# Row expansion by one-hot matmul: three bf16 parts replaced by a single fp32 operand, with the splitting pipeline and its semaphores removed

A Trainium2 kernel in raw Bass, reviewed for correctness before it was run.

## The reference

~~~python
import numpy as np
import jax
import jax.numpy as jnp
def _softmax(x, axis=-1):
    return jax.nn.softmax(x, axis=axis)
def _gelu(x):
    return jax.nn.gelu(x, approximate=True)
def _silu(x):
    return jax.nn.silu(x)
def _sigmoid(x):
    return jax.nn.sigmoid(x)
def _layernorm(x, axis=-1, eps=1e-05):
    m = jnp.mean(x, axis=axis, keepdims=True)
    v = jnp.var(x, axis=axis, keepdims=True)
    return (x - m) / jnp.sqrt(v + eps)
def _scatter_add(tgt, idx, src, axis=0):
    return tgt.at[idx].add(src)
def _segment_sum(src, seg, n):
    return jax.ops.segment_sum(src, seg, n)
kernel_name = 'mk_gnn_resnorm_d2_gnn_r32_97d25c'
def setup_inputs(seed: int=0):
    np.random.seed(seed)
    _w = jnp.asarray
    def _rec_inputs():
        import jax
        import jax.numpy as jnp
        _gk = jax.random.key(seed)
        x = -0.0002117 + 1 * jax.random.normal(jax.random.fold_in(_gk, 1), (3125, 256), jnp.float32)
        src = jax.random.randint(jax.random.fold_in(_gk, 2), (50000,), 0, 3125, jnp.int32)
        dst = jax.random.randint(jax.random.fold_in(_gk, 3), (50000,), 0, 3125, jnp.int32)
        _o = jnp.argsort(dst, stable=True)
        src = src[_o]
        dst = dst[_o]
        edge_weight = jax.random.uniform(jax.random.fold_in(_gk, 13), (50000,), jnp.float32, 0.0, 1)
        return (x, src, dst, edge_weight)
    x, src, dst, edge_weight = _rec_inputs()
    def _L0_gnn_setup():
        import jax, jax.numpy as jnp
        import numpy as np
        N = 3125
        E = 100000
        F_IN = 256
        F_OUT = 256
        key = jax.random.key(seed)
        k1, k2, k3, k4, k5 = jax.random.split(key, 5)
        x = jax.random.normal(k1, (N, F_IN), dtype=jnp.float32)
        edge_row = jax.random.randint(k2, (E,), 0, N, dtype=jnp.int32)
        edge_col = jax.random.randint(k3, (E,), 0, N, dtype=jnp.int32)
        edge_val = jax.random.uniform(k4, (E,), dtype=jnp.float32)
        W = jax.random.normal(k5, (2 * F_IN, F_OUT), dtype=jnp.float32) * (1.0 / np.sqrt(2 * F_IN))
        b = jnp.zeros((F_OUT,), dtype=jnp.float32)
        return {'x': x, 'edge_row': edge_row, 'edge_col': edge_col, 'edge_val': edge_val, 'W': W, 'b': b}
    _L0_gnn_all = _L0_gnn_setup()
    _L0_gnn_in = {k: v for k, v in _L0_gnn_all.items() if k in ('W', 'b')}
    del _L0_gnn_all
    def _L1_gnn_setup():
        import jax, jax.numpy as jnp
        import numpy as np
        N = 50000
        D = 256
        H = 8
        C = D // H
        E = 12500
        NEG_SLOPE = 0.2
        def _gatv2_layer(x, src, dst, Wl, Wr, att, b):
            n = x.shape[0]
            xl = (x @ Wl).reshape(n, H, C)
            xr = (x @ Wr).reshape(n, H, C)
            e = jax.nn.leaky_relu(xl[src] + xr[dst], NEG_SLOPE)
            score = jnp.einsum('ehc,hc->eh', e, att)
            smax = jax.ops.segment_max(score, dst, num_segments=n)
            ex = jnp.exp(score - smax[dst])
            denom = jax.ops.segment_sum(ex, dst, num_segments=n)
            alpha = ex / jnp.maximum(denom[dst], 1e-16)
            out = jax.ops.segment_sum(alpha[:, :, None] * xl[src], dst, num_segments=n)
            return out.reshape(n, H * C) + b
        key = jax.random.key(seed)
        ks = jax.random.split(key, 12)
        inp = {'edge_index': jax.random.randint(ks[0], (2, E), 0, N, dtype=jnp.int64) if jax.config.jax_enable_x64 else jax.random.randint(ks[0], (2, E), 0, N), 'node_embedding': jax.random.normal(ks[1], (N, D), jnp.float32) * 0.1}
        for i in range(2):
            inp[f'Wl{i}'] = jax.random.normal(ks[2 + 4 * i], (D, D), jnp.float32) / np.sqrt(D).astype(np.float32)
            inp[f'Wr{i}'] = jax.random.normal(ks[3 + 4 * i], (D, D), jnp.float32) / np.sqrt(D).astype(np.float32)
            inp[f'att{i}'] = jax.random.normal(ks[4 + 4 * i], (H, C), jnp.float32) / np.sqrt(C).astype(np.float32)
            inp[f'b{i}'] = jnp.zeros((D,), jnp.float32)
        return inp
    _L1_gnn_all = _L1_gnn_setup()
    _L1_gnn_in = {k: v for k, v in _L1_gnn_all.items() if k in ('Wl0', 'Wr0', 'att0', 'b0', 'Wl1', 'Wr1', 'att1', 'b1')}
    del _L1_gnn_all
    return {'x': x, 'src': src, 'dst': dst, 'edge_weight': edge_weight, 'L0_gnn_W': _L0_gnn_in['W'], 'L0_gnn_b': _L0_gnn_in['b'], 'L1_gnn_Wl0': _L1_gnn_in['Wl0'], 'L1_gnn_Wr0': _L1_gnn_in['Wr0'], 'L1_gnn_att0': _L1_gnn_in['att0'], 'L1_gnn_b0': _L1_gnn_in['b0'], 'L1_gnn_Wl1': _L1_gnn_in['Wl1'], 'L1_gnn_Wr1': _L1_gnn_in['Wr1'], 'L1_gnn_att1': _L1_gnn_in['att1'], 'L1_gnn_b1': _L1_gnn_in['b1']}
def reference(x, src, dst, edge_weight, L0_gnn_W, L0_gnn_b, L1_gnn_Wl0, L1_gnn_Wr0, L1_gnn_att0, L1_gnn_b0, L1_gnn_Wl1, L1_gnn_Wr1, L1_gnn_att1, L1_gnn_b1):
    import jax
    import jax.numpy as jnp
    def _L0_gnn_ref(x, edge_row, edge_col, edge_val, W, b):
        import jax, jax.numpy as jnp
        import numpy as np
        N = 3125
        E = 100000
        F_IN = 256
        F_OUT = 256
        gathered = edge_val[:, None] * x[edge_col]
        support = jax.ops.segment_sum(gathered, edge_row, num_segments=N)
        h = jnp.concatenate([x, support], axis=1)
        out = h @ W + b
        return jax.nn.relu(out)
    def _L1_gnn_ref(edge_index, node_embedding, Wl0, Wr0, att0, b0, Wl1, Wr1, att1, b1):
        import jax, jax.numpy as jnp
        import numpy as np
        N = 50000
        D = 256
        H = 8
        C = D // H
        E = 12500
        NEG_SLOPE = 0.2
        def _gatv2_layer(x, src, dst, Wl, Wr, att, b):
            n = x.shape[0]
            xl = (x @ Wl).reshape(n, H, C)
            xr = (x @ Wr).reshape(n, H, C)
            e = jax.nn.leaky_relu(xl[src] + xr[dst], NEG_SLOPE)
            score = jnp.einsum('ehc,hc->eh', e, att)
            smax = jax.ops.segment_max(score, dst, num_segments=n)
            ex = jnp.exp(score - smax[dst])
            denom = jax.ops.segment_sum(ex, dst, num_segments=n)
            alpha = ex / jnp.maximum(denom[dst], 1e-16)
            out = jax.ops.segment_sum(alpha[:, :, None] * xl[src], dst, num_segments=n)
            return out.reshape(n, H * C) + b
        n = node_embedding.shape[0]
        loops = jnp.arange(n, dtype=edge_index.dtype)
        src = jnp.concatenate([edge_index[0], loops])
        dst = jnp.concatenate([edge_index[1], loops])
        x = node_embedding
        for Wl, Wr, att, b in ((Wl0, Wr0, att0, b0), (Wl1, Wr1, att1, b1)):
            tmp = _gatv2_layer(x, src, dst, Wl, Wr, att, b)
            x = x + jax.nn.gelu(tmp, approximate=False)
        return x
    edge_index = jnp.stack([src, dst])
    x = _layernorm(x + _L0_gnn_ref(x, src, dst, edge_weight, L0_gnn_W, L0_gnn_b), axis=-1)
    x = _layernorm(x + _L1_gnn_ref(edge_index, x, L1_gnn_Wl0, L1_gnn_Wr0, L1_gnn_att0, L1_gnn_b0, L1_gnn_Wl1, L1_gnn_Wr1, L1_gnn_att1, L1_gnn_b1), axis=-1)
    return x
_drawn_inputs = setup_inputs
def setup_inputs(seed=0):
    import zlib
    import numpy as np
    out = dict(_drawn_inputs(seed))
    spreads = {'L0_gnn_b': (0.0, 0.1), 'L1_gnn_b0': (0.0, 0.1), 'L1_gnn_b1': (0.0, 0.304)}
    factors = {}
    for name, (base, spread) in spreads.items():
        noise = np.random.default_rng([zlib.crc32(name.encode()), seed]).standard_normal(out[name].shape)
        drawn = base * np.exp(spread * noise) if base else spread * noise
        out[name] = jnp.asarray(drawn.astype(out[name].dtype))
    for name, factor in factors.items():
        out[name] = (out[name] * factor).astype(out[name].dtype)
    return out
~~~

## The kernel before

This version passed the check below.

Parts that the change does not touch are left out, as marked.

~~~python
import concourse.bass as bass
from concourse import mybir
from contextlib import ExitStack
FP32 = mybir.dt.float32
BF16 = mybir.dt.bfloat16
I32 = mybir.dt.int32
ALU = mybir.AluOpType
ACT = mybir.ActivationFunctionType
AX = mybir.AxisListType.X
P = 128
N, D, H, E = 3125, 256, 8, 50000
C = D // H
NT = -(-N // P)
NP = NT * P
TAIL = N - (NT - 1) * P
NB = -(-E // P)
EB = NB + 1
EP = EB * P
CHUNKS = P // H
NI = -(-(NB + NT - 1) // CHUNKS) * CHUNKS
RUN = NI // CHUNKS
G = 4
NG = NI // G
IR = NI // G
NJ = NT - 1
VS = EB // G + NJ
VD = NG + NJ
XW = D + H
RW = D + 2 * H
UW = D + 1
BIG = 1.0e30
NO_EDGE_DST = float(NP + 800)
NOWHERE = -5000.0
SKIP = 60000.0
PIECES = 5
SLOPE = 0.2
EPS = 1e-5
LAST_EDGES = E - (P - 1) * EB
# ... lines 39 to 47 left out
def build(nc, x, src, dst, edge_weight, W0, b0, gat, out):
    top = ExitStack()
    def sb(name, shape, dt):
        return top.enter_context(nc.sbuf_tensor(name, shape, dt))
    def dram(name, shape, dt):
        return nc.dram_tensor(name, shape, dt)
    def group_of(value, most):
        return nc.s_assert_within(value, 0, most, skip_runtime_bounds_check_because="visit v is at tile j(v) <= v, and groups + tiles - 1 visits leave v - j(v) < groups")
    def piece(k):
        return slice(k * (NT // PIECES), (k + 1) * (NT // PIECES))
    def tiles_at(eng, at, count, most):
# ... lines 59 to 61 left out
    def stage():
# ... lines 63 to 70 left out
        def sem(name):
            sems.append(nc.alloc_semaphore(name=f"s{k}_{name}"))
            return sems[-1]
        ps = lambda name, shape: ctx.enter_context(nc.psum_tensor(f"p{k}_{name}", shape, FP32))
        return ctx, sem, ps
    with top:
# ... lines 77 to 94 left out
        tile_no = sb("tile_no", [P, NT], FP32)
        X = sb("X", [P, NT * D], FP32)
        Xv = X[:, :].rearrange("p (t d) -> p t d", d=D)
        gath = sb("gath", [P, 4 * G * RW], FP32)
        GATH = gath[:, :].rearrange("p (s g w) -> p s g w", s=4, g=G)
        node = sb("node", [P, 3 * NT * RW // 2], FP32)
        PARTS = node[:, :].bitcast(BF16).rearrange("p (k t w) -> p k t w", k=3, t=NT)
        ACC = node[:, 0:NT * RW].rearrange("p (t w) -> p t w", t=NT)
        SUP = node[:, 0:NT * D].rearrange("p (t d) -> p t d", t=NT)
        DSTM = sb("DSTM", [P, NI], FP32)
        WGT = sb("WGT", [P, NI], FP32)
        RESET = sb("RESET", [P, NI], FP32)
        MASK = sb("MASK", [P, NI], FP32)
        START = sb("START", [P, NI], FP32)
        SRCI = sb("SRCI", [P, NI], I32)
        POSI = sb("POSI", [P, NI], I32)
        JROW = sb("JROW", [1, NI + 2 * P], I32)
        FIRST = sb("FIRST", [P, 2, P], FP32)
        arena = sb("arena", [P, 5 * NI * H + 8], FP32)
        SC = arena[:, 0:NI * H]
        SELF = arena[:, NI * H:2 * NI * H]
        EX = arena[:, 2 * NI * H:4 * NI * H]
        RST = arena[:, 4 * NI * H:5 * NI * H + 1]
        D1 = EX[:, 0:NI * H]
        FW = EX[:, NI * H:2 * NI * H]
        LBC = sb("LBC", [P, 2, G * P], BF16)
        OHT = sb("OHT", [P, 2, G * P], BF16)
        OH = sb("OH", [P, 2, G, P], FP32)
        work = sb("work", [P, 4 * G * XW], FP32)
        Z = work[:, 0:2 * G * XW].rearrange("p (s w) -> p s w", s=2)
        T = work[:, 2 * G * XW:].rearrange("p (s w) -> p s w", s=2)
        GIDX = sb("GIDX", [P, 4, G], I32)
        ctx, sem, ps = stage()
        with ctx:
            M = node[:, 0:NT * EB]
            CUM = arena[:, 0:NT * EB]
# ... lines 131 to 133 left out
            WL = tmp_w[:, 2 * EB:3 * EB]
            SF = tmp_w[:, 3 * EB:4 * EB]
            DF = tmp_w[:, 4 * EB:5 * EB]
            PV = tmp_w[:, 5 * EB:6 * EB]
            BK = tmp_w[:, 6 * EB:7 * EB]
            POS = tmp_w[:, 7 * EB:8 * EB]
            JUNK = tmp_w[:, 8 * EB:9 * EB]
            small = ctx.enter_context(nc.sbuf_tensor("prep_small", [P, 400], FP32))
            PC = small[:, 0:1].bitcast(I32)
            RT = small[:, 8:8 + NT]
            CD = small[:, 40:40 + NT + NJ]
            OFF = small[:, 96:96 + NT]
            BI = small[:, 128:128 + 2 * NJ].bitcast(I32)
            BI2 = small[:, 176:176 + 2 * NJ].bitcast(I32)
            BND = small[:, 224:224 + 2 * NJ]
            VB = small[:, 344:344 + 2 * NJ]
            VBI = small[:, 176:176 + 2 * NJ].bitcast(I32)
            VBJ = small[:, 128:128 + 2 * NJ].bitcast(I32)
            JC = small[:, 280:280 + G + 2]
            JI = small[:, 296:296 + G + 2].bitcast(I32)
            BIX = small[:, 312:312 + G].bitcast(I32)
            BF = small[:, 320:320 + G]
# ... lines 156 to 158 left out
            LB16 = ctx.enter_context(nc.sbuf_tensor("loc16", [P, G, P], BF16))
            TI = FIRST[:, :, :].rearrange("p k v -> p (k v)").bitcast(I32)
# ... lines 161 to 170 left out
            with nc.Block() as block:
                @block.sync
                def _(sp):
# ... lines 174 to 178 left out
                    sp.dma_start(PC[1:P, :], dst[0:(P - 1) * EB].rearrange("(p c) -> p c", c=EB)[:, EB - 1:EB],
                                 allow_slow_non_contiguous=True).then_inc(loaded, 16)
                    sp.dma_start(Xv[:, 0:NT - 1, :], x[0:(NT - 1) * P, :].rearrange("(t p) d -> p t d", p=P)).then_inc(x_loaded, 16)
                    sp.dma_start(Xv[0:TAIL, NT - 1, :], x[(NT - 1) * P:N, :]).then_inc(x_loaded, 16)
                    sp.wait_ge(edges_ready, 1)
                    for arr, flat in ((SF, src_d), (DF, dst_d), (PV, prev_d), (WL, w_d)):
# ... lines 185 to 190 left out
                    sp.dma_start(step_d[0, 0:NI].rearrange("(g p) -> p g", p=IR), JI[0:IR, 0:G],
                                 allow_slow_non_contiguous=True).then_inc(steps_stored, 16)
                    sp.dma_start(step_d[0, NI:].rearrange("(k p) -> p k", p=P), JI[:, G:G + 2],
                                 allow_slow_non_contiguous=True).then_inc(steps_stored, 16)
                    sp.wait_ge(steps_stored, 32)
                    sp.dma_start(JROW[0:1, :], step_d[:, :]).then_inc(steps_back, 16)
# ... lines 197 to 202 left out
                def _(pool):
                    IMP = dict(allow_small_or_imprecise_dtypes=True)
# ... lines 205 to 224 left out
                def _(dve):
# ... lines 226 to 267 left out
                    for g in range(G):
                        link(dve.tensor_scalar(JUNK[:, 0:NJ], BND[:, NJ:2 * NJ], step_no[:, g:g + 1], 0.0,
                                               ALU.is_le, ALU.add, accum_out=JC[:, g:g + 1]))
                    dve.tensor_tensor(BF, step_no[:, :], JC[:, 0:G], ALU.subtract).then_inc(steps_ready, 1)
                    dve.wait_ge(steps_ready, 1)
                    dve.tensor_copy(BIX, BF).then_inc(steps_ready, 1)
# ... lines 274 to 307 left out
                def _(pe):
                    pe.wait_ge(counts_ready, 1)
                    pe.matmul(psum_off[:, 0:NT], before[:, :], RT, start=True, stop=False)
                    pe.matmul(psum_off[:, 0:NT], ones[:, :], CD[:, 0:NT], start=False, stop=True)
                    pe.matmul(psum_bnd[:, 0:2 * NJ], ones[:, :], CD[:, 1:1 + 2 * NJ], start=True, stop=True).then_inc(sums_ready, 1)
                    pe.wait_ge(rows_ready, 1)
                    for k, row in enumerate((PV2, PS, PP, PW, RS, MK, NS)):
                        if k >= 4:
                            pe.wait_ge(evac, k - 3)
                        for g in range(G):
                            ins = pe.transpose(psum_tr[k % 4][:, g * IR:(g + 1) * IR], row[:, g, :], ident[0:IR, 0:IR])
                        ins.then_inc(trans, 1)
            with nc.Block() as block:
                scan_tr, scan_ev, ch2 = sem("scan_tr"), sem("scan_ev"), sem("ch2")
                res, high, rest, middle, rest2 = sem("res"), sem("high"), sem("rest"), sem("middle"), sem("rest2")
                RX = arena[:, 0:NI * H].rearrange("p (r k h) -> p r k h", r=RUN, k=CHUNKS)
                R1 = EX[:, 0:NT * D]
                R1v = R1.rearrange("p (t d) -> p t d", d=D)
                @block.tensor
                def _(pe):
                    pe.wait_ge(res, 1)
                    for r in range(RUN):
                        b = r // 4
                        if b >= 4 and r % 4 == 0:
# ... lines 332 to 337 left out
                def _(dve):
                    link = Chain(dve, ch2)
                    dve.memset(RST[:, NI * H:], 0.0)
                    link(dve.tensor_copy(T[:, 0, 0:2 * P], TI))
                    link(dve.tensor_scalar(FIRST[:, :, :].rearrange("p k v -> p (k v)"), T[:, 0, 0:2 * P], float(P), None, ALU.mult))
                    dve.tensor_copy(RX, RESET[:, :].rearrange("p (k r) -> p r k", k=CHUNKS).unsqueeze(3).broadcast_to([P, RUN, CHUNKS, H])).then_inc(res, 1)
                    for k in range(PIECES):
                        dve.wait_ge(high, k + 1)
                        dve.tensor_tensor(R1v[:, piece(k)], Xv[:, piece(k)], PARTS[:, 0, piece(k), 0:D], ALU.subtract).then_inc(rest, 1)
                    for b in range(-(-RUN // 4)):
                        n = min(4, RUN - 4 * b) * P
                        dve.wait_ge(scan_tr, b + 1)
                        dve.tensor_copy(RST[:, b * 4 * P:b * 4 * P + n], psum_tr[b % 4][:, 0:n]).then_inc(scan_ev, 1)
                @block.gpsimd
                def _(pool):
                    for k in range(PIECES):
                        pool.wait_ge(middle, k + 1)
                        pool.tensor_tensor(R1v[:, piece(k)], R1v[:, piece(k)], PARTS[:, 1, piece(k), 0:D], ALU.subtract).then_inc(rest2, 1)
                @block.scalar
                def _(act):
                    act.wait_ge(x_loaded, 32)
                    for k in range(PIECES + 2):
                        if k < PIECES:
                            act.activation(PARTS[:, 0, piece(k), 0:D], Xv[:, piece(k)], ACT.Copy).then_inc(high, 1)
                        if 1 <= k <= PIECES:
                            act.wait_ge(rest, k)
                            act.activation(PARTS[:, 1, piece(k - 1), 0:D], R1v[:, piece(k - 1)], ACT.Copy).then_inc(middle, 1)
                        if k >= 2:
                            act.wait_ge(rest2, k - 1)
                            act.activation(PARTS[:, 2, piece(k - 2), 0:D], R1v[:, piece(k - 2)], ACT.Copy)
        ctx, sem, ps = stage()
        with ctx:
            U = gath[:, 0:4 * G * UW].rearrange("p (s g w) -> p s g w", s=4, g=G)
            expd = [ps(f"expd{k}", [P, 2, 512]) for k in range(2)]
            loc_in = [sem(f"loc_in{k}") for k in range(2)]
            hot_ready, exp_ready, u_ready, idx_ready = sem("hot_ready"), sem("exp_ready"), sem("u_ready"), sem("idx_ready")
            scattered = [sem(f"scattered{k}") for k in range(4)]
            turns = NG // 4
            with nc.Block() as block:
# ... lines 377 to 391 left out
                def _(dve):
                    def body(it):
                        for s in range(4):
                            q = 4 * it + s
                            dve.wait_ge(loc_in[s % 2], 16 * (2 * it + s // 2 + 1))
                            if it is not 0 or s > 1:
                                dve.wait_ge(exp_ready, q - 1)
                            dve.tensor_scalar(OHT[:, s % 2, :], LBC[:, s % 2, :], iota_p[:, 0:1], None, ALU.is_equal).then_inc(hot_ready, 1)
                            if it is not 0:
                                dve.wait_ge(scattered[s], 64 * it)
                            dve.tensor_copy(U[:, s, :, D], SRCI[:, bass.ds(G * q, G)])
                            dve.tensor_copy(GIDX[:, s, :], POSI[:, bass.ds(G * q, G)]).then_inc(idx_ready, 1)
                    quads(dve, body)
                @block.tensor
                def _(pe):
                    def body(it):
                        for s in range(4):
                            q = 4 * it + s
                            pe.wait_ge(hot_ready, q + 1)
                            if it is not 0 or s > 1:
                                pe.wait_ge(u_ready, q - 1)
                            for g, j in enumerate(tiles_at(pe, G * q, G, NT - 1)):
                                for k in range(3):
                                    ins = pe.matmul(expd[s % 2][:, g // 2, (g % 2) * D:(g % 2 + 1) * D], OHT[:, s % 2, g * P:(g + 1) * P],
                                                    PARTS[:, k, bass.ds(j, 1), 0:D], start=(k == 0), stop=(k == 2))
                            ins.then_inc(exp_ready, 1)
                    quads(pe, body)
                @block.scalar
                def _(act):
                    def body(it):
                        for s in range(4):
# ... lines 423 to 446 left out
        with ctx:
            U = gath[:, 0:4 * G * UW].rearrange("p (s g w) -> p s g w", s=4, g=G)
            LS = ctx.enter_context(nc.sbuf_tensor("src_local", [P, 2, G], FP32))
# ... lines 450 to 455 left out
            with nc.Block() as block:
# ... lines 457 to 477 left out
                def _(dve):
                    def hots(v, s, turn, past):
                        dve.wait_ge(rows_in[s], 16 * (turn + 1))
                        if past >= 2:
                            dve.wait_ge(sum_ready, v - 1)
                        dve.tensor_tensor(LS[:, s % 2, :], U[:, s, :, D], FIRST[:, 0, bass.ds(v, 1)].broadcast_to([P, G]), ALU.subtract).then_inc(loc_ready, 1)
                        dve.wait_ge(loc_ready, v + 1)
                        dve.tensor_tensor(OH[:, s % 2], iota_row[:, :].unsqueeze(1).broadcast_to([P, G, P]),
                                          LS[:, s % 2, :].unsqueeze(2).broadcast_to([P, G, P]), ALU.is_equal).then_inc(hot_ready, 1)
                    def add(v, s, past):
                        j = dve.value_load(JROW[0:1, bass.ds(NI + v, 1)], min_val=0, max_val=NJ)
                        dve.wait_ge(sum_ready, v + 1)
                        if past:
                            dve.wait_ge(added, v)
                        dve.tensor_tensor(SUP[:, bass.ds(j, 1), :], SUP[:, bass.ds(j, 1), :], sums[s][:, 0:D].unsqueeze(1), ALU.add).then_inc(added, 1)
                    def one(v, s, turn, past):
                        hots(v, s, turn, past)
# ... lines 495 to 511 left out
        WB = sb("WB", [P, 4 * D], FP32)
        VEC = sb("VEC", [P, 3, D], FP32)
        STATS = sb("STATS", [P, NT, 8], FP32)
        MOM = sb("MOM", [P, NT, 2], FP32)
        RSTD = sb("RSTD", [P, NT, 2], FP32)
        x1_d = dram("x1", [NP, D], FP32)
        X1 = arena[:, 0:NT * D].rearrange("p (t d) -> p t d", d=D)
        def lagged(eng, one, drain):
            for t in range(4):
                one(t, t, 0)
# ... lines 522 to 524 left out
            for t in range((NT // 4 - 1) * 4, NT + drain):
                one(t, t % 4, t // 4)
        def exists(t, k=0):
            return not isinstance(t, int) or 0 <= t + k < NT
        def past(t, k):
            return not isinstance(t, int) or t >= k
        XS = gath[:, 0:8 * D].rearrange("p (s w) -> p s w", s=4)
        XT = gath[:, 8 * D:12 * D].rearrange("p (s w) -> p s w", s=2)
        def layernorm(dve, moments, rooted, chain, count, normed, summed=None):
            link = Chain(dve, chain, count)
            for t in range(NT):
                if summed is not None and t % (NT // PIECES) == 0:
                    dve.wait_ge(summed, t // (NT // PIECES) + 1)
                ins = dve.bn_stats(STATS[:, t, 0:6], Xv[:, t, :])
            link(ins)
# ... lines 540 to 550 left out
        with ctx:
# ... lines 552 to 556 left out
            O = work[:, 0:2 * D].rearrange("p (s d) -> p s d", s=2)
            with nc.Block() as block:
                @block.sync
                def _(sp):
                    sp.dma_start(WB[:, :].rearrange("p (k n) -> p k n", k=4), W0.rearrange("(k p) n -> p k n", p=P)).then_inc(w_in, 16)
                    sp.dma_start(VEC[:, 0, :], b0.rearrange("(a n) -> a n", a=1).broadcast_to([P, D])).then_inc(w_in, 16)
                    for k in range(PIECES):
                        sp.wait_ge(normed, k + 1)
                        sp.dma_start(x1_d[:, :].rearrange("(t p) d -> p t d", p=P)[:, piece(k)], Xv[:, piece(k)]).then_inc(stored, 16)
                    sp.wait_ge(stored, 16 * PIECES)
                @block.gpsimd
                def _(pool):
                    pool.memset(gath[:, 12 * D:], 0.0)
                    def one(t, s, turn):
                        if past(t, 4):
                            pool.wait_ge(transposed, t - 3)
                        pool.tensor_copy(XS[:, s, 0:D].unsqueeze(1), Xv[:, bass.ds(t, 1), :])
                        pool.tensor_copy(XS[:, s, D:2 * D].unsqueeze(1), SUP[:, bass.ds(t, 1), :]).then_inc(copied, 1)
                    lagged(pool, one, 0)
                @block.scalar
                def _(act):
                    def one(t, s, turn):
                        act.wait_ge(transposed, t + 1)
                        if past(t, 2):
                            act.wait_ge(product, t - 1)
                        act.activation(XT[:, s % 2, :], psum_t[s % 2][:, :], ACT.Copy).then_inc(evacuated, 1)
                    lagged(act, one, 0)
                    act.wait_ge(moments, 1)
# ... lines 585 to 619 left out
        for layer, (Wl, Wr, att, bias) in enumerate(gat):
            ctx, sem, ps = stage()
            with ctx:
                psum_t = [ps(f"t{k}", [P, 512]) for k in range(2)]
                psum_o = [ps(f"o{k}", [P, 512]) for k in range(2)]
                w_in, copied, transposed, evacuated, product, att_ready, rows_copied = (
                    sem("w_in"), sem("copied"), sem("transposed"), sem("evacuated"), sem("product"), sem("att_ready"), sem("rows_copied"))
                lin_ready, z_ready, sums_ready, linear, relu_ready, self_ready = (
                    sem("lin_ready"), sem("z_ready"), sem("sums_ready"), sem("linear"), sem("relu_ready"), sem("self_ready"))
                rows_stored = [sem(f"rows_stored{k}") for k in range(4)]
                high, rest, middle, rest2 = sem("high"), sem("rest"), sem("middle"), sem("rest2")
                def part(at, n):
                    return arena[:, at:at + n]
                LR = part(0, 8 * RW).rearrange("p (s k w) -> p s k w", s=4, k=2)
                RES = part(8 * RW, 4 * RW).rearrange("p (s w) -> p s w", s=4)
                LIN = part(12 * RW, 2 * D).rearrange("p (k w) -> p k w", k=2)
                ZR = part(12 * RW + 2 * D, 2 * D).rearrange("p (s w) -> p s w", s=2)
                S8 = part(12 * RW + 4 * D, 2 * H).rearrange("p (k w) -> p k w", k=2)
                with nc.Block() as block:
                    @block.sync
                    def _(sp):
# ... lines 641 to 645 left out
                        def one(t, s, turn):
                            sp.wait_ge(linear, t + 1)
                            sp.dma_start(tab_d[bass.ds(P * t, P), :], LR[:, s, 0, 0:XW]).then_inc(rows_stored[s], 16)
                        lagged(sp, one, 0)
                        for s in range(4):
                            sp.wait_ge(rows_stored[s], 16 * len(range(s, NT, 4)))
                    @block.gpsimd
                    def _(pool):
                        def copy(t, s):
                            if past(t, 4):
                                pool.wait_ge(transposed, t - 3)
                            pool.tensor_copy(XS[:, s, 0:D].unsqueeze(1), Xv[:, bass.ds(t, 1), :]).then_inc(copied, 1)
                        def one(t, s, turn):
                            if exists(t, 3):
                                copy(t + 3, (s + 3) % 4)
                            if exists(t, -3):
                                s3 = (s - 3) % 4
                                pool.wait_ge(middle, t - 2)
                                pool.tensor_tensor(RES[:, s3, :].unsqueeze(1), RES[:, s3, :].unsqueeze(1), PARTS[:, 1, bass.ds(t - 3, 1), :],
                                                   ALU.subtract).then_inc(rest2, 1)
                            if exists(t, -2):
                                s2 = (s - 2) % 4
                                pool.wait_ge(high, t - 1)
                                pool.tensor_tensor(RES[:, s2, :].unsqueeze(1), LR[:, s2, 1, :].unsqueeze(1), PARTS[:, 0, bass.ds(t - 2, 1), :],
                                                   ALU.subtract).then_inc(rest, 1)
                        for t in range(3):
                            copy(t, t)
                        lagged(pool, one, 3)
                    @block.scalar
                    def _(act):
                        def evacuate(t, s):
                            act.wait_ge(transposed, t + 1)
                            if past(t, 2):
                                act.wait_ge(product, t - 1)
                            act.activation(XT[:, s % 2, 0:D], psum_t[s % 2][:, 0:D], ACT.Copy).then_inc(evacuated, 1)
                        def one(t, s, turn):
                            if exists(t, 1):
                                evacuate(t + 1, (s + 1) % 4)
                            if exists(t):
                                act.wait_ge(product, t + 1)
                                if past(t, 4):
                                    act.wait_ge(rest, t - 3)
                                    act.wait_ge(rows_stored[s], 16 * turn)
                                act.activation(LR[:, s, :, 0:D], psum_o[s % 2][:, :].rearrange("p (k d) -> p k d", k=2), ACT.Copy).then_inc(rows_copied, 1)
                            if exists(t, -4):
                                act.wait_ge(rest2, t - 3)
                                act.activation(PARTS[:, 2, bass.ds(t - 4, 1), :], RES[:, s, :].unsqueeze(1), ACT.Copy)
                            if exists(t, -3):
                                act.wait_ge(rest, t - 2)
                                act.activation(PARTS[:, 1, bass.ds(t - 3, 1), :], RES[:, (s - 3) % 4, :].unsqueeze(1), ACT.Copy).then_inc(middle, 1)
                            if exists(t, -2):
                                act.wait_ge(self_ready, t - 1)
                                act.activation(PARTS[:, 0, bass.ds(t - 2, 1), :], LR[:, (s - 2) % 4, 1, :].unsqueeze(1), ACT.Copy).then_inc(high, 1)
                        evacuate(0, 0)
                        lagged(act, one, 4)
                    @block.tensor
                    def _(pe):
                        def transpose(t, s):
                            pe.wait_ge(copied, t + 1)
                            if past(t, 2):
                                pe.wait_ge(evacuated, t - 1)
# ... lines 707 to 723 left out
                    def _(dve):
# ... lines 725 to 729 left out
                        def one(t, s, turn):
                            now, prev = exists(t), past(t, 1)
                            o = (s - 1) % 4
                            if now:
# ... lines 734 to 738 left out
                                if past(t, 2):
                                    dve.wait_ge(sums_ready, t - 1)
                                dve.tensor_tensor(ZR[:, s % 2, :], LR[:, s, 0, 0:D], LR[:, s, 1, 0:D], ALU.add).then_inc(z_ready, 1)
                            if prev:
                                if past(t, 2):
# ... lines 744 to 746 left out
                                dve.tensor_reduce(S8[:, 0, :], ZR[:, o % 2, :].rearrange("p (h c) -> p h c", c=C), AX, ALU.add)
                                dve.tensor_tensor(S8[:, 1, :], LR[:, o, 0, D:D + H], LR[:, o, 1, D:D + H], ALU.add).then_inc(sums_ready, 1)
                            if now:
                                dve.wait_ge(lin_ready, t + 1)
                                dve.tensor_reduce(LR[:, s, :, D:D + H], LIN.rearrange("p k (h c) -> p k h c", c=C), AX, ALU.add).then_inc(linear, 1)
                                dve.wait_ge(z_ready, t + 1)
                                dve.scalar_tensor_tensor(ZR[:, s % 2, :], ZR[:, s % 2, :], 0.0, VEC[:, 2, :], ALU.max, ALU.mult).then_inc(relu_ready, 1)
                            if prev:
                                dve.wait_ge(sums_ready, t)
                                dve.tensor_tensor(LR[:, o, 1, D + H:RW], S8[:, 0, :], S8[:, 1, :], ALU.add).then_inc(self_ready, 1)
                        lagged(dve, one, 1)
            ctx, sem, ps = stage()
            with ctx:
# ... lines 760 to 767 left out
                with nc.Block() as block:
# ... lines 769 to 804 left out
                    def _(pe):
                        def body(it):
                            for s in range(4):
                                q = 4 * it + s
                                pe.wait_ge(hot_ready, q + 1)
                                if not (it is 0 and s < 2):
                                    pe.wait_ge(z_ready, q - 1)
                                    pe.wait_ge(self_ready, q - 1)
                                for g, j in enumerate(tiles_at(pe, G * q, G, NT - 1)):
                                    for k in range(3):
                                        ins = pe.matmul(expd[s % 2][:, g, 0:RW], OHT[:, s % 2, g * P:(g + 1) * P],
                                                        PARTS[:, k, bass.ds(j, 1), :], start=(k == 0), stop=(k == 2))
                                ins.then_inc(exp_ready, 1)
                        quads(pe, body)
                    @block.vector
                    def _(dve):
                        Zv = Z.rearrange("p s (g w) -> p s g w", g=G)
                        Tv = T.rearrange("p s (g h c) -> p s g h c", g=G, h=H)
                        def hots(q, s2, turn2, first):
                            dve.wait_ge(loc_in[s2], 16 * (turn2 + 1))
                            if not first:
                                dve.wait_ge(exp_ready, q - 1)
                            dve.tensor_scalar(OHT[:, s2, :], LBC[:, s2, :], iota_p[:, 0:1], None, ALU.is_equal).then_inc(hot_ready, 1)
                        def add(q, s4, turn4, first):
                            dve.wait_ge(gathered[s4], 64 * (turn4 + 1))
                            dve.wait_ge(exp_ready, q + 1)
                            if not first:
                                dve.wait_ge(relu_ready, 2 * (q - 1))
                            dve.tensor_tensor(Zv[:, s4 % 2], expd[s4 % 2][:, :, 0:XW], GATH[:, s4, :, 0:XW], ALU.add).then_inc(z_ready, 1)
                        def score(q, s2):
                            dve.wait_ge(relu_ready, 2 * q + 2)
                            TR = Tv[:, s2, :, :, 0:C]
# ... lines 837 to 856 left out
                    def _(act):
                        Zv = Z.rearrange("p s (g w) -> p s g w", g=G)
                        Tv = T.rearrange("p s (g h c) -> p s g h c", g=G, h=H)
                        def body(it, ahead=True):
                            for s in range(4):
                                q = 4 * it + s
# ... lines 863 to 865 left out
                                act.activation(SELF[:, bass.ds(G * H * q, G * H)].rearrange("p (g h) -> p g h", g=G),
                                               expd[s % 2][:, :, XW:RW], ACT.Copy).then_inc(self_ready, 1)
                                act.activation(Tv[:, s % 2, :, :, 0:C], Zv[:, s % 2, :, 0:D].rearrange("p g (h c) -> p g h c", h=H),
                                               ACT.Relu).then_inc(relu_ready, 1)
                                act.activation(Tv[:, s % 2, :, :, C], Zv[:, s % 2, :, D:XW], ACT.Copy).then_inc(relu_ready, 1)
                                if ahead:
                                    act.wait_ge(gathered[s], 64 * (it + 1))
                                    act.wait_ge(spilled[s], 16 * (it + 1))
                                    act.activation(GIDX[:, s, :], SRCI[:, bass.ds(G * (q + 4), G)], ACT.Copy).then_inc(idx_ready, 1)
                        for s in range(4):
                            act.activation(GIDX[:, s, :], SRCI[:, G * s:G * (s + 1)], ACT.Copy).then_inc(idx_ready, 1)
                        body(0)
                        with act.Fori(1, turns - 1) as it:
# ... lines 879 to 881 left out
            with ctx:
                psum_f = [ps(f"f{k}", [P, 512]) for k in range(4)]
                BANKS = -(-RUN // 4)
                HALF = BANKS // 2 * 4
                W = NI * H
                SM = ctx.enter_context(nc.sbuf_tensor(f"summary{layer}", [P, 8], FP32))
                CR = ctx.enter_context(nc.sbuf_tensor(f"carries{layer}", [P, 2], FP32))
                KH = ctx.enter_context(nc.sbuf_tensor(f"by_head{layer}", [H, 10, CHUNKS], FP32))
# ... lines 890 to 900 left out
                with nc.Block() as block:
                    @block.vector
                    def _(dve):
# ... lines 904 to 932 left out
                        for k, arr in enumerate((SC, SELF)):
                            dve.wait_ge(barred, k + 1)
                            dve.tensor_tensor(krh(arr), krh(arr), rkh(FW), ALU.subtract).then_inc(shifted, 1)
                    @block.gpsimd
                    def _(pool):
                        pool.memset(ACC, 0.0)
                        pool.wait_ge(masked, 2)
                        for arr, add in ((SC, MASK), (SELF, START)):
                            arr3 = arr.rearrange("p (i h) -> p i h", h=H)
                            pool.tensor_tensor(arr3, arr3, add[:, :].unsqueeze(2).broadcast_to([P, NI, H]), ALU.add).then_inc(barred, 1)
                    @block.tensor
                    def _(pe):
# ... lines 945 to 963 left out
                    def _(act):
                        for dst_buf, full, done in ((D1, to_rows, rows_ev), (FW, to_cols, cols_ev)):
                            for b in range(BANKS):
                                n = min(4, RUN - 4 * b) * P
                                act.wait_ge(full, b + 1)
                                act.activation(dst_buf[:, b * 4 * P:b * 4 * P + n], psum_f[b % 4][:, 0:n], ACT.Copy).then_inc(done, 1)
                        EXv = EX.rearrange("p (i w) -> p i w", w=2 * H)
                        act.wait_ge(shifted, 2)
# ... lines 972 to 974 left out
                    def _(sp):
                        SLOW = dict(allow_slow_non_contiguous=True)
# ... lines 977 to 989 left out
            with ctx:
                sums = [ps(f"sums{k}", [P, 512]) for k in range(4)]
                rows_in = [sem(f"rows_in{k}") for k in range(4)]
                LS = ctx.enter_context(nc.sbuf_tensor(f"dst_local{layer}", [P, 2, G], FP32))
                LD = ctx.enter_context(nc.sbuf_tensor(f"dst_visit{layer}", [P, 4, G], FP32))
# ... lines 995 to 998 left out
                PG = 2
                EXv = EX.rearrange("p (i w) -> p i w", w=2 * H)
                with nc.Block() as block:
# ... lines 1002 to 1008 left out
                    def weigh(eng, s, g0, g1):
                        V = GATH[:, s, g0:g1, 0:D].rearrange("p g (h c) -> p g h c", h=H)
# ... lines 1011 to 1029 left out
                    def _(act):
                        def body(it):
                            for s in range(4):
                                v = 4 * it + s
                                j, q = visit(act, v)
                                if it is not 0:
                                    act.wait_ge(loc_ready, v - 3)
                                act.activation(LD[:, s, :], DSTM[:, bass.ds(G * q, G)], ACT.Copy).then_inc(dst_ready, 1)
                                act.wait_ge(rows_in[s], 16 * (it + 1))
                                act.activation(GATH[:, s, :, D:RW], EXv[:, bass.ds(G * q, G), :], ACT.Copy).then_inc(appended, 1)
                        quads(act, body)
                    @block.tensor
# ... lines 1042 to 1055 left out
                    def _(dve):
                        def hots(v, s, it, first):
# ... lines 1058 to 1060 left out
                            dve.tensor_tensor(LS[:, s % 2, :], LD[:, s, :], FIRST[:, 1, bass.ds(v, 1)].broadcast_to([P, G]),
                                              ALU.subtract).then_inc(loc_ready, 1)
                            dve.wait_ge(appended, v + 1)
                            weigh(dve, s, PG, G)
                            dve.wait_ge(loc_ready, v + 1)
                            dve.tensor_tensor(OH[:, s % 2], iota_row[:, :].unsqueeze(1).broadcast_to([P, G, P]),
                                              LS[:, s % 2, :].unsqueeze(2).broadcast_to([P, G, P]), ALU.is_equal).then_inc(hot_ready, 1)
                        def add(v, s, first):
                            j = dve.value_load(JROW[0:1, bass.ds(NI + P + v, 1)], min_val=0, max_val=NJ)
# ... lines 1070 to 1083 left out
            with ctx:
                XL = EX[:, 0:NT * D].rearrange("p (t d) -> p t d", d=D)
                x1_in = sem("x1_in")
                SW = work[:, 0:NT * H].rearrange("p (t h) -> p t h", h=H)
                DN = work[:, NT * H:2 * NT * H].rearrange("p (t h) -> p t h", h=H)
# ... lines 1089 to 1094 left out
                with nc.Block() as block:
# ... lines 1096 to 1112 left out
                    def _(dve):
# ... lines 1114 to 1119 left out
                        for k in range(PIECES):
                            Y = XL[:, piece(k)]
# ... lines 1122 to 1153 left out
_INS = ['x', 'src', 'dst', 'edge_weight', 'L0_gnn_W', 'L0_gnn_b', 'L1_gnn_Wl0', 'L1_gnn_Wr0', 'L1_gnn_att0', 'L1_gnn_b0',
        'L1_gnn_Wl1', 'L1_gnn_Wr1', 'L1_gnn_att1', 'L1_gnn_b1']
def kernel(**inputs):
# ... lines 1157 to 1161 left out
    for name in _INS:
        a = np.ascontiguousarray(inputs[name])
        arrays[f"in_{name}"] = a
        ins.append(nc.dram_tensor(f"in_{name}", a.shape, mybir.dt.from_np(a.dtype), kind="ExternalInput").ap())
    out = nc.dram_tensor("out_0", (N, D), FP32, kind="ExternalOutput").ap()
# ... lines 1167 to 1171 left out
~~~

## The change

The kernel expands node rows to edges by multiplying a transposed one-hot by the node table, and it used to hold that table as three bf16 parts whose sum restores the fp32 value. The change makes the one-hot fp32 and multiplies it once by the fp32 rows: `Xv` itself in the first layer and a new `TARGET` view of `node` in the attention layers. The copies and subtractions that built the parts go away on ScalarE, VectorE and GpSimd, along with the `high`, `rest`, `middle` and `rest2` semaphores and the `RES` and `R1` scratch. TensorE now waits itself for the load of `x`, and the pipelines drain over fewer trips.

~~~diff
--- before.py
+++ after.py
@@ -97,9 +97,9 @@
         Xv = X[:, :].rearrange("p (t d) -> p t d", d=D)
         gath = sb("gath", [P, 4 * G * RW], FP32)
         GATH = gath[:, :].rearrange("p (s g w) -> p s g w", s=4, g=G)
         node = sb("node", [P, 3 * NT * RW // 2], FP32)
-        PARTS = node[:, :].bitcast(BF16).rearrange("p (k t w) -> p k t w", k=3, t=NT)
+        TARGET = node[:, 0:NT * RW].rearrange("p (t w) -> p t w", t=NT)
         ACC = node[:, 0:NT * RW].rearrange("p (t w) -> p t w", t=NT)
         SUP = node[:, 0:NT * D].rearrange("p (t d) -> p t d", t=NT)
         DSTM = sb("DSTM", [P, NI], FP32)
         WGT = sb("WGT", [P, NI], FP32)
@@ -117,9 +117,9 @@
         RST = arena[:, 4 * NI * H:5 * NI * H + 1]
         D1 = EX[:, 0:NI * H]
         FW = EX[:, NI * H:2 * NI * H]
         LBC = sb("LBC", [P, 2, G * P], BF16)
-        OHT = sb("OHT", [P, 2, G * P], BF16)
+        OHT = sb("OHT", [P, 2, G * P], FP32)
         OH = sb("OH", [P, 2, G, P], FP32)
         work = sb("work", [P, 4 * G * XW], FP32)
         Z = work[:, 0:2 * G * XW].rearrange("p (s w) -> p s w", s=2)
         T = work[:, 2 * G * XW:].rearrange("p (s w) -> p s w", s=2)
@@ -318,12 +318,10 @@
                             ins = pe.transpose(psum_tr[k % 4][:, g * IR:(g + 1) * IR], row[:, g, :], ident[0:IR, 0:IR])
                         ins.then_inc(trans, 1)
             with nc.Block() as block:
                 scan_tr, scan_ev, ch2 = sem("scan_tr"), sem("scan_ev"), sem("ch2")
-                res, high, rest, middle, rest2 = sem("res"), sem("high"), sem("rest"), sem("middle"), sem("rest2")
+                res = sem("res")
                 RX = arena[:, 0:NI * H].rearrange("p (r k h) -> p r k h", r=RUN, k=CHUNKS)
-                R1 = EX[:, 0:NT * D]
-                R1v = R1.rearrange("p (t d) -> p t d", d=D)
                 @block.tensor
                 def _(pe):
                     pe.wait_ge(res, 1)
                     for r in range(RUN):
@@ -340,32 +338,12 @@
                     dve.memset(RST[:, NI * H:], 0.0)
                     link(dve.tensor_copy(T[:, 0, 0:2 * P], TI))
                     link(dve.tensor_scalar(FIRST[:, :, :].rearrange("p k v -> p (k v)"), T[:, 0, 0:2 * P], float(P), None, ALU.mult))
                     dve.tensor_copy(RX, RESET[:, :].rearrange("p (k r) -> p r k", k=CHUNKS).unsqueeze(3).broadcast_to([P, RUN, CHUNKS, H])).then_inc(res, 1)
-                    for k in range(PIECES):
-                        dve.wait_ge(high, k + 1)
-                        dve.tensor_tensor(R1v[:, piece(k)], Xv[:, piece(k)], PARTS[:, 0, piece(k), 0:D], ALU.subtract).then_inc(rest, 1)
                     for b in range(-(-RUN // 4)):
                         n = min(4, RUN - 4 * b) * P
                         dve.wait_ge(scan_tr, b + 1)
                         dve.tensor_copy(RST[:, b * 4 * P:b * 4 * P + n], psum_tr[b % 4][:, 0:n]).then_inc(scan_ev, 1)
-                @block.gpsimd
-                def _(pool):
-                    for k in range(PIECES):
-                        pool.wait_ge(middle, k + 1)
-                        pool.tensor_tensor(R1v[:, piece(k)], R1v[:, piece(k)], PARTS[:, 1, piece(k), 0:D], ALU.subtract).then_inc(rest2, 1)
-                @block.scalar
-                def _(act):
-                    act.wait_ge(x_loaded, 32)
-                    for k in range(PIECES + 2):
-                        if k < PIECES:
-                            act.activation(PARTS[:, 0, piece(k), 0:D], Xv[:, piece(k)], ACT.Copy).then_inc(high, 1)
-                        if 1 <= k <= PIECES:
-                            act.wait_ge(rest, k)
-                            act.activation(PARTS[:, 1, piece(k - 1), 0:D], R1v[:, piece(k - 1)], ACT.Copy).then_inc(middle, 1)
-                        if k >= 2:
-                            act.wait_ge(rest2, k - 1)
-                            act.activation(PARTS[:, 2, piece(k - 2), 0:D], R1v[:, piece(k - 2)], ACT.Copy)
         ctx, sem, ps = stage()
         with ctx:
             U = gath[:, 0:4 * G * UW].rearrange("p (s g w) -> p s g w", s=4, g=G)
             expd = [ps(f"expd{k}", [P, 2, 512]) for k in range(2)]
@@ -403,18 +381,18 @@
                             dve.tensor_copy(GIDX[:, s, :], POSI[:, bass.ds(G * q, G)]).then_inc(idx_ready, 1)
                     quads(dve, body)
                 @block.tensor
                 def _(pe):
+                    pe.wait_ge(x_loaded, 32)
                     def body(it):
                         for s in range(4):
                             q = 4 * it + s
                             pe.wait_ge(hot_ready, q + 1)
                             if it is not 0 or s > 1:
                                 pe.wait_ge(u_ready, q - 1)
                             for g, j in enumerate(tiles_at(pe, G * q, G, NT - 1)):
-                                for k in range(3):
-                                    ins = pe.matmul(expd[s % 2][:, g // 2, (g % 2) * D:(g % 2 + 1) * D], OHT[:, s % 2, g * P:(g + 1) * P],
-                                                    PARTS[:, k, bass.ds(j, 1), 0:D], start=(k == 0), stop=(k == 2))
+                                ins = pe.matmul(expd[s % 2][:, g // 2, (g % 2) * D:(g % 2 + 1) * D], OHT[:, s % 2, g * P:(g + 1) * P],
+                                                Xv[:, bass.ds(j, 1), :], start=True, stop=True)
                             ins.then_inc(exp_ready, 1)
                     quads(pe, body)
                 @block.scalar
                 def _(act):
@@ -626,13 +604,11 @@
                     sem("w_in"), sem("copied"), sem("transposed"), sem("evacuated"), sem("product"), sem("att_ready"), sem("rows_copied"))
                 lin_ready, z_ready, sums_ready, linear, relu_ready, self_ready = (
                     sem("lin_ready"), sem("z_ready"), sem("sums_ready"), sem("linear"), sem("relu_ready"), sem("self_ready"))
                 rows_stored = [sem(f"rows_stored{k}") for k in range(4)]
-                high, rest, middle, rest2 = sem("high"), sem("rest"), sem("middle"), sem("rest2")
                 def part(at, n):
                     return arena[:, at:at + n]
                 LR = part(0, 8 * RW).rearrange("p (s k w) -> p s k w", s=4, k=2)
-                RES = part(8 * RW, 4 * RW).rearrange("p (s w) -> p s w", s=4)
                 LIN = part(12 * RW, 2 * D).rearrange("p (k w) -> p k w", k=2)
                 ZR = part(12 * RW + 2 * D, 2 * D).rearrange("p (s w) -> p s w", s=2)
                 S8 = part(12 * RW + 4 * D, 2 * H).rearrange("p (k w) -> p k w", k=2)
                 with nc.Block() as block:
@@ -657,21 +633,11 @@
                             pool.tensor_copy(XS[:, s, 0:D].unsqueeze(1), Xv[:, bass.ds(t, 1), :]).then_inc(copied, 1)
                         def one(t, s, turn):
                             if exists(t, 3):
                                 copy(t + 3, (s + 3) % 4)
-                            if exists(t, -3):
-                                s3 = (s - 3) % 4
-                                pool.wait_ge(middle, t - 2)
-                                pool.tensor_tensor(RES[:, s3, :].unsqueeze(1), RES[:, s3, :].unsqueeze(1), PARTS[:, 1, bass.ds(t - 3, 1), :],
-                                                   ALU.subtract).then_inc(rest2, 1)
-                            if exists(t, -2):
-                                s2 = (s - 2) % 4
-                                pool.wait_ge(high, t - 1)
-                                pool.tensor_tensor(RES[:, s2, :].unsqueeze(1), LR[:, s2, 1, :].unsqueeze(1), PARTS[:, 0, bass.ds(t - 2, 1), :],
-                                                   ALU.subtract).then_inc(rest, 1)
                         for t in range(3):
                             copy(t, t)
-                        lagged(pool, one, 3)
+                        lagged(pool, one, 0)
                     @block.scalar
                     def _(act):
                         def evacuate(t, s):
                             act.wait_ge(transposed, t + 1)
@@ -683,22 +649,15 @@
                                 evacuate(t + 1, (s + 1) % 4)
                             if exists(t):
                                 act.wait_ge(product, t + 1)
                                 if past(t, 4):
-                                    act.wait_ge(rest, t - 3)
                                     act.wait_ge(rows_stored[s], 16 * turn)
                                 act.activation(LR[:, s, :, 0:D], psum_o[s % 2][:, :].rearrange("p (k d) -> p k d", k=2), ACT.Copy).then_inc(rows_copied, 1)
-                            if exists(t, -4):
-                                act.wait_ge(rest2, t - 3)
-                                act.activation(PARTS[:, 2, bass.ds(t - 4, 1), :], RES[:, s, :].unsqueeze(1), ACT.Copy)
-                            if exists(t, -3):
-                                act.wait_ge(rest, t - 2)
-                                act.activation(PARTS[:, 1, bass.ds(t - 3, 1), :], RES[:, (s - 3) % 4, :].unsqueeze(1), ACT.Copy).then_inc(middle, 1)
                             if exists(t, -2):
                                 act.wait_ge(self_ready, t - 1)
-                                act.activation(PARTS[:, 0, bass.ds(t - 2, 1), :], LR[:, (s - 2) % 4, 1, :].unsqueeze(1), ACT.Copy).then_inc(high, 1)
+                                act.activation(TARGET[:, bass.ds(t - 2, 1), :], LR[:, (s - 2) % 4, 1, :].unsqueeze(1), ACT.Copy)
                         evacuate(0, 0)
-                        lagged(act, one, 4)
+                        lagged(act, one, 2)
                     @block.tensor
                     def _(pe):
                         def transpose(t, s):
                             pe.wait_ge(copied, t + 1)
@@ -810,11 +769,10 @@
                                 if not (it is 0 and s < 2):
                                     pe.wait_ge(z_ready, q - 1)
                                     pe.wait_ge(self_ready, q - 1)
                                 for g, j in enumerate(tiles_at(pe, G * q, G, NT - 1)):
-                                    for k in range(3):
-                                        ins = pe.matmul(expd[s % 2][:, g, 0:RW], OHT[:, s % 2, g * P:(g + 1) * P],
-                                                        PARTS[:, k, bass.ds(j, 1), :], start=(k == 0), stop=(k == 2))
+                                    ins = pe.matmul(expd[s % 2][:, g, 0:RW], OHT[:, s % 2, g * P:(g + 1) * P],
+                                                    TARGET[:, bass.ds(j, 1), :], start=True, stop=True)
                                 ins.then_inc(exp_ready, 1)
                         quads(pe, body)
                     @block.vector
                     def _(dve):
~~~

## The check

The check is the build for the chip, then a run in the instruction-level simulator with its race detector on. The run must end, and the outputs must be finite and agree with the reference within bounds. The ways it can end:

A. it passes
B. a data race: two accesses to the same memory (SBUF, PSUM or DRAM) that nothing orders, a PSUM bank conflict among them
C. a semaphore race: a wait that different increments can meet, or an increment or clear that is not ordered with a wait and can change what the wait sees
D. deadlock or hang: instructions wait on each other for ever, whether the build finds the cycle, the simulator stops, or the run times out
E. NaN or inf turns up in an output or on the way
F. wrong values: finite, but they differ from the reference by more than the check allows
G. a read of memory that was never written or still holds another tile's data, or an access out of bounds
H. the build refuses the kernel: no space, an operand or instruction that the hardware rules do not allow, or a check of the builder such as low-precision accumulation
I. the chip stops the program with an error

## The review, before the run

**Load of X (least trusted).** Two DMAs write `Xv` in the first preparation block, each with `.then_inc(x_loaded, 16)`. The only visible wait used to be `act.wait_ge(x_loaded, 32)` in the second block of the same stage. That wait is deleted, and `pe.wait_ge(x_loaded, 32)` now stands in the next stage, after `ctx, sem, ps = stage()`.

`stage()` collects its semaphores with `sems.append(nc.alloc_semaphore(...))`. Such a list serves to clear and free them when `ctx` exits. The allocation of `x_loaded` is hidden, but its old uses lie entirely in the preparation stage, so `sem("x_loaded")` there is the likely form.

If so, two things break:
- At stage exit no engine has observed the 32 increments. A barrier between engines does not order the completion of these two sync-queue DMAs, which no engine has waited for, so the clear is unordered with those increments.
- After the clear the handle names a semaphore at 0, or one reissued in the new stage. Reissued as `loc_in[k]`, the wait is met at 32 by the wrong DMAs. Reissued as `hot_ready`, PE wants 32 while DVE stops for `exp_ready` at q = 2. Not reissued, PE waits for ever.

A longer-lived `x_loaded` would close this.

**LR slots.** ScalarE rewrites `LR[:, s]` at tile t, and the slot last held tile t-4.
- The table store is covered by `rows_stored[s]` at `16 * turn`.
- DVE's use of t-4 ends with its `self_ready` increment. ScalarE waited for count t-3 at trip t-2.
- ScalarE's own read into `TARGET` at trip t-2 precedes `evacuated` t+1, issued at trip t-1. PE needs that before the product of tile t, and ScalarE waits `product` t+1. Dropping `rest` is therefore safe: GpSimd no longer reads LR.

**Trip counts.** NT = 25.
- The static tail starts at t = 20. With drain 2 ScalarE runs to t = 26 and writes `TARGET` tiles 0..24.
- With drain 0 GpSimd copies tiles 0..2 ahead and 3..24 in trips 0..21.
- `self_ready` at t-1 is exactly the increment for tile t-2. All removed semaphores lose both their waits and their increments in the visible code.

**node reuse.** `TARGET`, `ACC` and `SUP` alias. SUP's readers, the TARGET writes, PE's reads, `pool.memset(ACC, 0.0)` and the ACC phase lie in different blocks. The buffer still needs its old size, because `M` takes 25·392 = 9800 words of 10200.

**Initialisation.** The old split read all 128 partitions of `Xv` and passed, so the tail rows beyond 53 are initialised. The 272 columns that TARGET takes from `LR` are all written by the `self_ready` increment.

**PSUM.** Outputs are 256 or 272 fp32 columns, within one bank. Two 256-column outputs share a bank, each with `start=True, stop=True`. The Trainium skill's page "PSUM — Partial Sum Buffer" says a starting matmul clears bits, not data, so the finished neighbour survives. The `exp_ready` and `u_ready` or `z_ready` handshakes are unchanged.

**OHT.** DVE still waits `exp_ready` at q-1 before it overwrites a slot. Both matmul operands are now fp32, matching the other fp32 products. A dynamic `bass.ds(j, 1)` on the moving operand was already used.

**Space.** OHT grows from 2048 to 4096 bytes per partition. The visible permanent tensors total about 201 KB including WB, VEC and the statistics, plus a few KB of hidden constants. The Trainium skill's page "SBUF — State Buffer" puts about 208 KiB per partition as usable on trn2. Hidden preparation tensors leave a little doubt.

**Numerics.** A one-hot row selects one fp32 value per output, so one fp32 product replaces the three-part sum without harm.

Chances: A 30%, B 4%, C 33%, D 23%, E 1%, F 2%, G 1%, H 5%, I 1%.

Forecast: C

## The result

The version failed with a semaphore race.

~~~text
SemaphoreRace: Pool (I-471) clears semaphore 102:s1_x_loaded from 32 to 0 but is not ordered after these increments of it, which may then land after it:
  SP (I-61) (incremented it to 32)
~~~

## The repair

A later version passed the same check. Against the failing version:

~~~diff
--- before.py
+++ after.py
@@ -326,18 +326,19 @@
                     pe.wait_ge(res, 1)
                     for r in range(RUN):
                         b = r // 4
                         if b >= 4 and r % 4 == 0:
                             pe.wait_ge(scan_ev, b - 3)
                         ins = pe.transpose(psum_tr[b % 4][:, (r % 4) * P:(r % 4 + 1) * P],
                                            arena[:, r * P:(r + 1) * P], ident[:, :])
                         if r % 4 == 3 or r == RUN - 1:
                             ins.then_inc(scan_tr, 1)
+                    pe.wait_ge(x_loaded, 32)
                 @block.vector
                 def _(dve):
                     link = Chain(dve, ch2)
                     dve.memset(RST[:, NI * H:], 0.0)
                     link(dve.tensor_copy(T[:, 0, 0:2 * P], TI))
                     link(dve.tensor_scalar(FIRST[:, :, :].rearrange("p k v -> p (k v)"), T[:, 0, 0:2 * P], float(P), None, ALU.mult))
                     dve.tensor_copy(RX, RESET[:, :].rearrange("p (k r) -> p r k", k=CHUNKS).unsqueeze(3).broadcast_to([P, RUN, CHUNKS, H])).then_inc(res, 1)
                     for b in range(-(-RUN // 4)):
                         n = min(4, RUN - 4 * b) * P
@@ -376,19 +377,18 @@
                                 dve.wait_ge(exp_ready, q - 1)
                             dve.tensor_scalar(OHT[:, s % 2, :], LBC[:, s % 2, :], iota_p[:, 0:1], None, ALU.is_equal).then_inc(hot_ready, 1)
                             if it is not 0:
                                 dve.wait_ge(scattered[s], 64 * it)
                             dve.tensor_copy(U[:, s, :, D], SRCI[:, bass.ds(G * q, G)])
                             dve.tensor_copy(GIDX[:, s, :], POSI[:, bass.ds(G * q, G)]).then_inc(idx_ready, 1)
                     quads(dve, body)
                 @block.tensor
                 def _(pe):
-                    pe.wait_ge(x_loaded, 32)
                     def body(it):
                         for s in range(4):
                             q = 4 * it + s
                             pe.wait_ge(hot_ready, q + 1)
                             if it is not 0 or s > 1:
                                 pe.wait_ge(u_ready, q - 1)
                             for g, j in enumerate(tiles_at(pe, G * q, G, NT - 1)):
                                 ins = pe.matmul(expd[s % 2][:, g // 2, (g % 2) * D:(g % 2 + 1) * D], OHT[:, s % 2, g * P:(g + 1) * P],
                                                 Xv[:, bass.ds(j, 1), :], start=True, stop=True)
~~~

## Which parts matter

Each of these was run through the same check:

- only the part of the repair at lines 335 to 335 (from `@block.vector`) of the failing version: deadlocked ("DeadlockException: Deadlock detected! / simulate(): machine quiescent with 8 timeline(s) still parked — deadlock: /   core 0 I-1006: parked on SemWait { wait: SyncWait { sync_type: semaphore, id: 103, ant_name: Some("s2_exp_ready"), wait_mode: sem_ge_imm, wait_value: Some(1), wait_reg: None }, receive_overhead_ns: 4 }")
- only the part of the repair at lines 385 to 385 (from `pe.wait_ge(x_loaded, 32)`) of the failing version: failed with a semaphore race, as before

## Why

The fault is a wait that moved past the end of its semaphore's life. Two DMAs on the sync queue load `Xv` in the first block of the preparation stage, each with `.then_inc(x_loaded, 16)`, so the full count is 32. Before the change, the wait shown for it was `act.wait_ge(x_loaded, 32)` in the second block of that same stage. The change deleted the whole ScalarE body there, wait included. It put `pe.wait_ge(x_loaded, 32)` at the head of TensorE's program in the next stage, after `ctx, sem, ps = stage()`.

The tool prints the semaphore as `s1_x_loaded`, while `exp_ready` of the next stage appears as `s2_exp_ready`. So `x_loaded` belongs to the preparation stage, and GpSimd clears it before the new wait runs. In the failing version no wait on `x_loaded` orders that clear after the loads.

In the simulated run the value was already 32 when it was cleared: "clears semaphore 102:s1_x_loaded from 32 to 0". Nothing made that so, and the checker reports that the increments "may then land after it". "SP (I-61)" is one of the two loads; the message does not say which.

The misplaced wait holds a second fault, and the part runs separate the two.

- **Only the added wait, with the late one kept:** the semaphore race was no longer reported and the run deadlocked. A timeline is parked on `s2_exp_ready` with `wait_value: Some(1)`. In code order, TensorE's `pe.wait_ge(x_loaded, 32)` stands before its first matmul, so before every `ins.then_inc(exp_ready, 1)`. VectorE wants `exp_ready` at 1 in its third group: in the first trip with s = 2, q = 2 and the wait is for q - 1. So TensorE waits for a count that was cleared, and the engines that need `exp_ready` wait for TensorE.
- **Only the late wait removed:** "failed with a semaphore race, as before". No wait for the load is left in the printed code.

Both parts are therefore needed. `pe.wait_ge(x_loaded, 32)` at the end of TensorE's program in the preparation stage's second block has an engine see the full count before that block ends, and so before the clear. It also puts the load ahead of TensorE's later reads of `Xv`. Deleting the wait in the next stage removes the deadlock. This is a cure: the ordering is real, and it restores in TensorE what ScalarE used to provide. Its place after the transposes lets them run before TensorE waits for the load.

The fp32 `OHT`, `TARGET`, the single matmul, the shorter drains and the other removed semaphores have nothing to do with the failure. They stand unchanged in the version that passed.

Some things stay open. Which engine I-1006 is cannot be told, since ScalarE's waits in that block are left out. The message also does not show what number 102 meant in the next stage. `s2_exp_ready` has id 103, although the preparation stage allocates more semaphores (`scan_tr`, `res`) in its second block, which points to numbers being issued again. If 102 became `hot_ready`, allocated just before `exp_ready`, it would stop at 2, because VectorE is held at its third group. If it was not reissued, it would stay at 0. Neither reaches 32. Keeping `x_loaded` alive beyond the stage and leaving the wait where it was might also serve; not run.

## On a chip

Yes: the code and the deadlock run indicate that TensorE would normally wait for 32 on a semaphore already cleared, and the kernel would hang. According to the report a load's increment could also land after the clear, since no wait on `x_loaded` stands before it. A late increment would then corrupt the count of whatever that semaphore number serves next. No run on a chip is shown.

## The review in hindsight

The forecast was right, and the cause was named exactly. The deciding step was to ask which stage owns the semaphore behind the moved wait: "its old uses lie entirely in the preparation stage". From there the review stated the mechanism that the tool reported: "the clear is unordered with those increments."

It also foresaw the second fault, that after the clear "the handle names a semaphore at 0, or one reissued in the new stage". The part run with only the added wait bears this out with its deadlock on `s2_exp_ready`. The case it worked out for `hot_ready`, with VectorE stopped "for `exp_ready` at q = 2", agrees with the parked wait value of 1, though the message does not name the engine.

The allocation of `x_loaded` is in lines left out, so the 30% kept for a pass was a fair allowance.

## What to carry to other kernels

When an engine's program is deleted, list every wait in it and ask which one was the last to see a DMA's full count before the semaphore is cleared. When a wait moves to another block or stage, check that its semaphore still lives there: a wait past the clear can hang, and the clear itself can race with the increments if no wait before it sees the full count. Put the replacement wait inside the semaphore's own stage, check that both the clear and every reader of the loaded data are ordered after it, and remove the late one. Here either step alone still failed.
